# A change to a kernel

A Trainium2 kernel in Tile for eight cores. Each change is traced through the code before it is run; then its result is given, and at the end why.

## The inputs

From the reference program:

~~~python
kernel_name = 'mk_adaln_d1_jaxref_r8_1b26e7'
~~~

The reference program's inputs, by name, type and shape, before any split over the cores:

~~~text
L0_attn_x: bfloat16 [8, 1024, 128]
L0_attn_ln1_w: bfloat16 [6, 128]
L0_attn_ln1_b: bfloat16 [6, 128]
L0_attn_wq: bfloat16 [6, 128, 128]
L0_attn_wk: bfloat16 [6, 128, 128]
L0_attn_wv: bfloat16 [6, 128, 128]
L0_attn_wo: bfloat16 [6, 128, 128]
L0_attn_bo: bfloat16 [6, 128]
L0_attn_ln2_w: bfloat16 [6, 128]
L0_attn_ln2_b: bfloat16 [6, 128]
L0_attn_w1: bfloat16 [6, 128, 512]
L0_attn_w2: bfloat16 [6, 512, 128]
L0_ffn_w_gate: bfloat16 [352, 128]
L0_ffn_w_up: bfloat16 [352, 128]
L0_ffn_w_down: bfloat16 [128, 352]
L0_c: bfloat16 [8, 128]
L0_wmod: bfloat16 [128, 768]
~~~

## The kernel

This version passes the check below.

~~~python
from types import SimpleNamespace
import numpy as np
from concourse import mybir
F32 = mybir.dt.float32
F16 = mybir.dt.float16
BF16 = mybir.dt.bfloat16
I32 = mybir.dt.int32
F32R = mybir.dt.float32r
I16 = mybir.dt.int16
AF = mybir.ActivationFunctionType
OP = mybir.AluOpType
AX = mybir.AxisListType
ALL = ("core_a", "core_b", "hbm")
DEPTH = 6
LN_EPS = 1e-5
def input_shard_spec():
    return {"L0_attn_x": (ALL, None, None), "L0_c": (ALL, None)}
def _consts():
    ident = np.eye(128, dtype=np.float32)
    mask = np.kron(np.eye(8, dtype=np.float32), np.ones((16, 16), np.float32))
    c32 = np.concatenate([ident, mask], axis=1)
    cen = ident - np.float32(1.0 / 128.0)
    c16 = np.concatenate([ident, cen], axis=1).astype(np.float16)
    return c32, c16
def kernel(tc, ins, outs):
    nc = tc.nc
    V, S, G, T = nc.vector, nc.scalar, nc.gpsimd, nc.tensor
    ET = mybir.EngineType
    out = outs[0]
    x_in, c_in = ins["L0_attn_x"], ins["L0_c"]
    c32_np, c16_np = _consts()
    c32_d = nc.inline_tensor(c32_np, name="c32")
    c16_d = nc.inline_tensor(c16_np, name="c16")
    with (
        tc.sbuf_pool(name="const", bufs=1) as cp,
        tc.sbuf_pool(name="work", bufs=2) as wp,
        tc.sbuf_pool(name="wq", bufs=1) as wp1,
        tc.sbuf_pool(name="small", bufs=4) as sp,
        tc.psum_pool(name="res", bufs=1) as rp,
        tc.psum_pool(name="tp", bufs=2) as tpp,
        tc.psum_pool(name="gp", bufs=1) as gpp,
        tc.psum_pool(name="mm", bufs=3) as mp,
    ):
        def mm(out_, lhsT, rhs, start=True, stop=True):
            T.matmul(out_, lhsT, rhs, start=start, stop=stop, skip_group_check=True)
        c32 = cp.tile([128, 256], F32, name="c32s")
        c16 = cp.tile([128, 256], F16, name="c16s")
        x0 = cp.tile([128, 8, 128], BF16, name="x0")
        rows = cp.tile([30, 128], BF16, name="rows")
        wqkv = cp.tile([128, DEPTH, 3, 128], BF16, name="wqkv")
        wo_b = cp.tile([128, DEPTH, 128], BF16, name="wo_b")
        w1 = cp.tile([128, DEPTH, 512], BF16, name="w1")
        w2 = cp.tile([128, DEPTH, 4, 128], BF16, name="w2")
        wmod = cp.tile([128, 768], BF16, name="wmod")
        wf_b = cp.tile([128, 1120], BF16, name="wf_b")
        xv = x_in[0].rearrange("(p j) d -> p j d", p=128)
        crow = cp.tile([1, 128], BF16, name="crow")
        def lw(n, l0, l1):
            return ins["L0_attn_" + n][l0:l1].rearrange("l p d -> p l d")
        S.dma_start(out=crow[:], in_=c_in[:, :])
        S.dma_start(out=wmod[:, 0:256], in_=ins["L0_wmod"][:, 0:256])
        S.preload_act_table_set("natural_log_exp_and_others")
        S.dma_start(out=c16[:], in_=c16_d[:, :])
        S.dma_start(out=wmod[:, 256:768], in_=ins["L0_wmod"][:, 256:768])
        for i, n in enumerate(("ln1_w", "ln1_b", "ln2_w", "ln2_b", "bo")):
            G.dma_start(out=rows[6 * i:6 * i + 6, :], in_=ins["L0_attn_" + n][:, :])
        nc.sync.dma_start(out=x0[:, 0:4], in_=xv[:, 0:4])
        nc.sync.dma_start(out=x0[:, 4:8], in_=xv[:, 4:8])
        nc.sync.dma_start(out=c32[:], in_=c32_d[:, :])
        for i, n in ((1, "wk"), (0, "wq"), (2, "wv")):
            nc.sync.dma_start(out=wqkv[:, :, i], in_=lw(n, 0, 6))
        for l0, l1 in ((0, 1), (1, 6)):
            nc.sync.dma_start(out=w1[:, l0:l1], in_=lw("w1", l0, l1))
            nc.sync.dma_start(out=w2[:, l0:l1], in_=ins["L0_attn_w2"][l0:l1].rearrange("l (c p) d -> p l c d", p=128))
            if l0 == 0:
                nc.sync.dma_start(out=wo_b[:], in_=lw("wo", 0, 6))
        for i, n in enumerate(("w_gate", "w_up")):
            w = ins["L0_ffn_" + n]
            G.memset(wf_b[96:128, 384 * i + 256:384 * i + 384], 0.0)
            nc.sync.dma_start(out=wf_b[:, 384 * i:384 * i + 256].rearrange("p (c d) -> p c d", c=2),
                              in_=w[0:256, :].rearrange("(c p) d -> p c d", p=128))
            nc.sync.dma_start(out=wf_b[0:96, 384 * i + 256:384 * i + 384], in_=w[256:352, :])
        nc.sync.dma_start(out=wf_b[:, 768:1120], in_=ins["L0_ffn_w_down"][:, :])
        id32, mask = c32[:, 0:128], c32[:, 128:256]
        id16, cen = c16[:, 0:128], c16[:, 128:256]
        eps = cp.tile([128, 1], F32, name="eps")
        V.memset(eps[:], LN_EPS)
        ones_r = cp.tile([128, 128], F32, name="ones_r")
        V.memset(ones_r[:], 1.0)
        ones_b = cp.tile([128, 1], BF16, name="ones_b")
        V.memset(ones_b[:], 1.0)
        onesb2 = cp.tile([128, 128], BF16, name="onesb2")
        V.memset(onesb2[:], 1.0)
        rows16 = cp.tile([30, 128], F32, name="rows16")
        vec = cp.tile([128, 31], F32, name="vec")
        vecb = cp.tile([128, 31], BF16, name="vecb")
        idb = cp.tile([128, 128], BF16, name="idb")
        mask_r = cp.tile([128, 128], F32R, name="mask_r")
        cen_r = cp.tile([128, 128], F32R, name="cen_r")
        wo = cp.tile([128, DEPTH, 128], F32R, name="wo")
        w99 = cp.tile([128, DEPTH], F32, name="w99")
        bias = cp.tile([128, DEPTH, 6], F32, name="bias")
        wqk = cp.tile([128, DEPTH, 2, 128], F16, name="wqk")
        wv = cp.tile([128, DEPTH, 128], F32R, name="wv")
        w1f = cp.tile([128, DEPTH, 512], F16, name="w1f")
        w12 = cp.tile([128, DEPTH, 128], F16, name="w12")
        cc = cp.tile([128, DEPTH, 128], F32, name="cc")
        fb = cp.tile([128, DEPTH, 128], BF16, name="fb")
        def prep(l):
            t = {}
            def pool_a():
                t["sa"] = wp.tile([128, 384], F32R, name="sa")
                G.tensor_scalar(t["sa"][:], wqkv[:, l].rearrange("p a b -> p (a b)"), vec[:, 1 + l:2 + l], 1.0, OP.mult, OP.mult)
                t["bob"] = wp.tile([128, 128], BF16, name="bob")
                G.tensor_copy(t["bob"][:], vecb[:, 25 + l:26 + l].to_broadcast([128, 128]))
            def pool_b():
                t["s1"] = wp.tile([128, 512], F16, name="s1")
                G.tensor_scalar(t["s1"][:], w1[:, l], w99[:, l:l + 1], 1.0, OP.mult, OP.mult)
            def qkv_mm():
                t["pa"] = ps = mp.tile([128, 512], F32, tag="mm", name="pa")
                mm(ps[:, 0:384], cen_r[:], t["sa"][:])
                mm(ps[:, 384:385], wqkv[:, l, 0], vecb[:, 7 + l:8 + l])
                mm(ps[:, 385:386], wqkv[:, l, 2], vecb[:, 7 + l:8 + l])
                for c in range(4):
                    mm(ps[:, 386 + c:387 + c], w1[:, l, 128 * c:128 * c + 128], vecb[:, 19 + l:20 + l])
            def qk_ev():
                S.copy(wqk[:, l].rearrange("p a b -> p (a b)"), t["pa"][:, 0:256])
            def v_ev():
                ps = t["pa"]
                S.copy(bias[:, l], ps[:, 384:390])
                S.copy(wv[:, l], ps[:, 256:384])
                G.tensor_scalar(bias[:, l, 2:6], bias[:, l, 2:6], 0.99, 1.0, OP.mult, OP.mult)
                t["bv"] = wp.tile([128, 128], F32R, name="bv")
                G.tensor_copy(t["bv"][:], bias[:, l, 1:2].to_broadcast([128, 128]))
                t["cb"] = wp.tile([128, 4, 128], F16, name="cb")
                G.tensor_copy(t["cb"][:], bias[:, l, 2:6].unsqueeze(2).to_broadcast([128, 4, 128]))
            def w1_mm():
                t["pb"] = mp.tile([128, 512], F32, tag="mm", name="pb")
                mm(t["pb"][:], cen, t["s1"][:])
            def w1_ev():
                S.copy(w1f[:, l], t["pb"][:])
            def w1t_mm():
                t["pc"] = mp.tile([128, 1024], F16, tag="mm", name="pc")
                for c in range(4):
                    T.transpose(t["pc"][:, 128 * c:128 * c + 128], w1f[:, l, 128 * c:128 * c + 128], id16)
            def w1t_ev():
                t["w1T"] = wp.tile([128, 512], F16, name="w1T")
                S.copy(t["w1T"][:], t["pc"][:, 0:512])
            def w2_mm():
                t["pd"] = ps = gpp.tile([128, 512], F32, tag="g", name="pd")
                for c in range(4):
                    mm(ps[:, 0:128], t["w1T"][:, 128 * c:128 * c + 128], w2[:, l, c], c == 0, c == 3)
                for c in range(4):
                    mm(ps[:, 128:256], t["cb"][:, c], w2[:, l, c], c == 0, c == 3)
                mm(ps[:, 256:384], t["bv"][:], wo[:, l], True, False)
                mm(ps[:, 256:384], t["bob"][:], idb[:], False, True)
            def cc_ev():
                V.tensor_scalar(cc[:, l], t["pd"][:, 256:384], 0.125, None, OP.mult)
            def w12_ev():
                V.tensor_scalar(w12[:, l], t["pd"][:, 0:128], 0.01 / 0.99, None, OP.mult)
            def fb_ev():
                V.tensor_scalar(fb[:, l], t["pd"][:, 128:256], 0.01 / 0.99 / 128, None, OP.mult)
            def everything():
                for f in (pool_a, pool_b, qkv_mm, qk_ev, v_ev, w1_mm, w1_ev, w1t_mm, w1t_ev, w2_mm, cc_ev, w12_ev, fb_ev):
                    f()
            return SimpleNamespace(**{k: v for k, v in locals().items() if callable(v)})
        def moments(src, n):
            st = sp.tile([128, n, 6], F32, name="st")
            mv = sp.tile([128, n, 2], F32, name="mv")
            for j in range(n):
                V.bn_stats(st[:, j], src(j))
            for j in range(n):
                V.bn_aggr(mv[:, j], st[:, j])
            return mv
        def stats(src, n):
            mv = moments(src, n)
            return mv, rstd(mv, n)
        def rstd(mv, n):
            lnv = sp.tile([128, n], F32, name="lnv")
            S.activation(lnv[:], mv[:, :, 1], AF.Ln, bias=eps[:, 0:1])
            r = sp.tile([128, n], F32, name="r")
            S.activation(r[:], lnv[:], AF.Exp, scale=-0.5)
            return r
        def norm_act(dst, src, mv, r, n):
            nmr = sp.tile([128, n], F32, name="nmr")
            V.scalar_tensor_tensor(nmr[:], mv[:, :, 0], -1.0, r[:], OP.mult, OP.mult)
            for j in range(n):
                S.activation(dst(j), src(j), AF.Identity, bias=nmr[:, j:j + 1], scale=r[:, j:j + 1])
        res = [rp.tile([128, 4, 128], F32, name=f"res{h}") for h in range(2)]
        mod = cp.tile([128, 6, 128], F32, name="mod")
        sgb = cp.tile([128, 128], F16, name="sgb")
        hx = cp.tile([128, 8, 128], F32, name="hx")
        mv0, r0 = {}, {}
        def x0_stats(h):
            mv0[h] = moments(lambda j: x0[:, 4 * h + j], 4)
        def modulation():
            cps = mp.tile([128, 512], F32, tag="mm", name="cps")
            mm(cps[:, 0:1], crow[:], ones_b[0:1, :])
            V.tensor_copy(vec[:, 0:1], cps[:, 0:1])
            sg = cp.tile([128, 3], F32, name="sg")
            S.activation(sg[:, 0:1], vec[:, 0:1], AF.Exp, scale=-1.0)
            S.activation(sg[:, 1:2], sg[:, 0:1], AF.Ln, bias=1.0)
            S.activation(sg[:, 2:3], sg[:, 1:2], AF.Exp, scale=-1.0)
            return sg
        def modulation2(sg):
            V.tensor_scalar(sgb[:], ones_r[:], sg[:, 2:3], vec[:, 0:1], OP.mult, OP.mult)
            mps = mp.tile([128, 512], F32, tag="mm", name="mps")
            mm(mps[:, 0:128], sgb[:], wmod[:, 128:256])
            V.tensor_scalar(mod[:, 1], mps[:, 0:128], 1.0, None, OP.add)
            seed_sa()
        def seed_sa():
            for h in range(2):
                mm(res[h][:], sgb[:], wmod[:, 0:128].unsqueeze(1).to_broadcast([128, 4, 128]), True, True)
        def h_a(h):
            norm_act(lambda j: hx[:, 4 * h + j], lambda j: x0[:, 4 * h + j], mv0[h], r0[h], 4)
        def h_b(h):
            hb = hx[:, 4 * h:4 * h + 4]
            V.tensor_tensor(hb, hb, mod[:, 1].unsqueeze(1).to_broadcast([128, 4, 128]), OP.mult)
            V.tensor_tensor(res[h][:], res[h][:], hb, OP.add)
        def vectors():
            V.tensor_copy(rows16[:], rows[:])
            vps = gpp.tile([128, 512], F32, tag="g", name="vps")
            T.transpose(vps[:, 0:30], rows16[:], id32[0:30, 0:30])
            V.tensor_copy(vec[:, 1:31], vps[:, 0:30])
            V.tensor_copy(vecb[:, 1:31], vec[:, 1:31])
        def pool_consts():
            G.tensor_copy(cen_r[:], cen)
            G.tensor_copy(mask_r[:], mask)
            G.tensor_copy(idb[:], id16)
            G.tensor_scalar(w99[:], vec[:, 13:19], 0.99, 1.0, OP.mult, OP.mult)
        preps = [prep(l) for l in range(DEPTH)]
        def ln_T(nm):
            y = wp.tile([128, 8, 128], F16, name="y" + nm)
            yT = wp.tile([128, 8, 128], F16, name="yT" + nm)
            def half(h):
                for p in range(2):
                    a = 4 * h + 2 * p
                    src = res[h][:, 2 * p:2 * p + 2]
                    _, r = stats(lambda j: src[:, j], 2)
                    V.tensor_tensor(y[:, a:a + 2], src, r[:].unsqueeze(2).to_broadcast([128, 2, 128]), OP.mult)
                    tp = tpp.tile([128, 2, 128], F16, tag="tp", name="tp" + nm)
                    for j in range(2):
                        T.transpose(tp[:, j], y[:, a + j], id16)
                    V.tensor_copy(yT[:, a:a + 2], tp[:])
            return y, yT, half
        class LN:
            def __init__(self, nm):
                self.nm = nm
                self.y = [wp.tile([128, 4, 128], F16, name=f"y{nm}{h}") for h in range(2)]
                self.yT = [wp.tile([128, 4, 128], F16, name=f"yT{nm}{h}") for h in range(2)]
                self.r, self.tp, self.mv = {}, {}, {}
            def src(self, p):
                return res[p // 2][:, 2 * (p % 2):2 * (p % 2) + 2]
            def st(self, p, rs=True):
                self.mv[p] = moments(lambda j: self.src(p)[:, j], 2)
                if rs:
                    self.rs(p)
            def rs(self, p):
                self.r[p] = rstd(self.mv[p], 2)
            def tt(self, p):
                y = self.y[p // 2][:, 2 * (p % 2):2 * (p % 2) + 2]
                V.tensor_tensor(y, self.src(p), self.r[p][:].unsqueeze(2).to_broadcast([128, 2, 128]), OP.mult)
                tp = tpp.tile([128, 2, 128], F16, tag="tp", name="tp" + self.nm)
                for j in range(2):
                    T.transpose(tp[:, j], y[:, j], id16)
                self.tp[p] = tp
            def ev(self, p, act):
                (S.copy if act else V.tensor_copy)(self.yT[p // 2][:, 2 * (p % 2):2 * (p % 2) + 2], self.tp[p][:])
        def warm(n):
            t = mp.tile([128, 512], F32, tag="mm", name="warm")
            for _ in range(n):
                mm(t[:], id16, w1f[:, 0])
        def ln1_start(N):
            N.st(0)
            N.st(1)
        def ln1_mid(N):
            N.tt(0)
            N.tt(1)
            N.ev(0, True)
            N.ev(1, True)
        def attn(l, N, fill):
            ek = [wp.tile([128, 4, 128], BF16, name=f"ek{h}") for h in range(2)]
            qp, eq, sps, lns, lne, qs = {}, {}, {}, {}, {}, {}
            def k_mm(h):
                kp = mp.tile([128, 4, 128], F32, tag="mm", name="kp")
                for j in range(4):
                    mm(kp[:, j], N.yT[h][:, j], wqk[:, l, 1])
                S.activation(ek[h][:], kp[:], AF.Exp)
            def q_mm(h):
                qp[h] = mp.tile([128, 4, 128], F32, tag="mm", name="qps")
                mm(qp[h][:], wqk[:, l, 0], N.yT[h][:])
            def q_exp(h):
                eq[h] = wp.tile([128, 4, 128], F32R, name="eq")
                S.activation(eq[h][:], qp[h][:], AF.Exp, bias=bias[:, l, 0:1])
            def q_sum(h):
                sps[h] = tpp.tile([128, 512], F32, tag="tp", name="sps")
                mm(sps[h][:], mask_r[:], eq[h][:])
            def q_inv(h):
                lns[h] = wp.tile([128, 512], F32, name="lns")
                S.activation(lns[h][:], sps[h][:], AF.Ln)
                lne[h] = wp.tile([128, 4, 128], F32, name="lne")
                S.activation(lne[h][:].rearrange("p a b -> p (a b)"), lns[h][:], AF.Exp, scale=-1.0)
            def q_fin(h):
                qs[h] = wp.tile([128, 4, 128], F16, name="qs")
                V.tensor_tensor(qs[h][:], eq[h][:], lne[h][:], OP.mult)
            gt = None
            def alloc_g():
                nonlocal gt
                gt = gpp.tile([128, 512], F32, tag="g", name="gt")
            def g_mm(h):
                for j in range(4):
                    mm(gt[:, 0:128], N.y[h][:, j], ek[h][:, j], h + j == 0, h + j == 4)
                for j in range(4):
                    mm(gt[:, 128:129], ek[h][:, j], ones_b[:], False, h + j == 4)
            k_mm(0)
            q_mm(0)
            q_exp(0)
            fill("e0")
            N.ev(2, False)
            fill("e1")
            N.ev(3, False)
            fill("e2")
            k_mm(1)
            fill("k")
            q_mm(1)
            q_exp(1)
            q_sum(0)
            q_inv(0)
            alloc_g()
            g_mm(0)
            g_mm(1)
            gts = wp.tile([128, 128], F32R, name="gts")
            V.tensor_copy(gts[:], gt[:, 0:128])
            rs = sp.tile([128, 1], F32, name="rsk")
            V.reciprocal(rs[:], gt[:, 128:129])
            q_sum(1)
            q_inv(1)
            mm(gt[:, 256:384], wv[:, l], gts[:])
            cxs = wp.tile([128, 128], F32R, name="cxs")
            V.tensor_tensor(cxs[:], gt[:, 256:384], mask, OP.mult)
            mm(gt[:, 384:512], cxs[:], wo[:, l])
            fill("g0")
            q_fin(0)
            M = wp.tile([128, 128], F16, name="M")
            V.scalar_tensor_tensor(M[:], gt[:, 384:512], rs[:, 0:1], cc[:, l], OP.mult, OP.add)
            fill("g1")
            q_fin(1)
            for h in range(2):
                for j in range(4):
                    mm(res[h][:, j], qs[h][:, j], M[:], False, True)
            fill("g")
        def ffn(l, fill, last):
            L = LN("f")
            hp, hd = {}, {}
            def h_mm(h, c):
                hp[h, c] = gpp.tile([128, 512], F32, tag="g", name="hpg") if c == 3 else mp.tile([128, 512], F32, tag="mm", name="hp")
                mm(hp[h, c][:], w1f[:, l, 128 * c:128 * c + 128], L.yT[h][:])
            def relu(h, c, act):
                hd[h, c] = wp.tile([128, 512], F16, name="hd", bufs=4)
                b = bias[:, l, 2 + c:3 + c]
                if act:
                    S.activation(hd[h, c][:], hp[h, c][:], AF.Relu, bias=b)
                else:
                    V.tensor_scalar(hd[h, c][:], hp[h, c][:], b, 0.0, OP.add, OP.max)
            def o_mm(h, c):
                for j in range(4):
                    mm(res[h][:, j], hd[h, c][:, 128 * j:128 * j + 128], w2[:, l, c], False, True)
            def const_mm(h):
                mm(res[h][:], onesb2[:], fb[:, l].unsqueeze(1).to_broadcast([128, 4, 128]), False, True)
            def lin_mm(h):
                for j in range(4):
                    mm(res[h][:, j], L.yT[h][:, j], w12[:, l], False, True)
            L.st(0)
            L.st(1)
            L.st(2)
            warm(2)
            L.tt(0)
            L.tt(1)
            const_mm(0)
            fill("p0")
            L.ev(0, True)
            L.ev(1, True)
            L.st(3)
            L.tt(2)
            h_mm(0, 0)
            relu(0, 0, True)
            h_mm(0, 1)
            L.ev(2, False)
            L.tt(3)
            h_mm(0, 2)
            relu(0, 1, False)
            relu(0, 2, True)
            L.ev(3, False)
            lin_mm(0)
            h_mm(0, 3)
            o_mm(0, 0)
            relu(0, 3, False)
            o_mm(0, 1)
            const_mm(1)
            h_mm(1, 0)
            relu(1, 0, True)
            o_mm(0, 2)
            h_mm(1, 1)
            relu(1, 1, False)
            h_mm(1, 2)
            relu(1, 2, True)
            o_mm(0, 3)
            lin_mm(1)
            N = None if last else LN("a")
            h_mm(1, 3)
            relu(1, 3, True)
            if not last:
                N.st(0)
            o_mm(1, 0)
            if not last:
                N.st(1)
            o_mm(1, 1)
            o_mm(1, 2)
            o_mm(1, 3)
            if not last:
                fill("w")
                N.st(2)
                N.st(3)
                fill("w2")
                warm(3)
                N.tt(0)
                N.tt(1)
                N.ev(0, True)
                N.ev(1, True)
                N.tt(2)
                N.tt(3)
            return N
        def quant(dst, src, nb, bview, am_view, pool, nm, xe, re, dts):
            dt, sdt = dts
            it, em, cm = (I32, 0x7F800000, 1.5 * 2 ** 22) if dt is F32 else (I16, 0x7C00, 768.0)
            am = wp.tile([128, nb], F32, name="am" + nm)
            V.tensor_reduce(am[:], am_view, AX.X, OP.max, apply_absolute_value=True)
            yield
            rs = wp.tile([128, nb], F32, name="rs" + nm)
            V.tensor_scalar(rs[:], am[:], (1.0 + 2.0 ** -21) / 6.0, 1e-12, OP.mult, OP.max)
            yield
            V.reciprocal(rs[:], rs[:])
            sc = wp.tile([128, nb], sdt, name="sc" + nm)
            V.tensor_scalar(sc[:], am[:], 1.0 / 6.0, 1e-12, OP.mult, OP.max)
            yield
            xn = pool.tile([128, nb * 16], dt, name="xn" + nm)
            ct = pool.tile([128, nb * 16], dt, name="ct" + nm)
            xe[0].tensor_tensor(bview(xn, False), src, bview(rs, True), OP.mult)
            yield
            V.tensor_scalar(ct[:].bitcast(it), xn[:].bitcast(it), em, None, OP.bitwise_and)
            yield
            V.tensor_scalar(ct[:], ct[:], 1.0, cm, OP.max, OP.mult)
            yield
            re.tensor_tensor(xn[:], xn[:], ct[:], OP.add)
            yield
            re.tensor_tensor(xn[:], xn[:], ct[:], OP.subtract)
            yield
            xe[1].tensor_tensor(dst, bview(xn, False), bview(sc, True), OP.mult)
            yield
        wguT = cp.tile([128, 2, 352], F16, name="wguT")
        wdT = cp.tile([128, 3, 128], F16, name="wdT")
        wq16 = cp.tile([128, 6, 128], F16, name="wq16")
        wd16 = cp.tile([128, 352], F16, name="wd16")
        def kb(a):
            return lambda t, b: (t[:].rearrange("p (a b) -> p a b", a=a).unsqueeze(2).to_broadcast([128, a, 16, t.shape[1] // a])
                                 if b else t[:].rearrange("p (a k b) -> p a k b", a=a, k=16))
        def quant_gu(i):
            src = wf_b[:, 384 * i:384 * i + 384]
            return quant(wq16[:, 3 * i:3 * i + 3].rearrange("p a (k b) -> p a k b", k=16),
                  src.rearrange("p (a b k) -> p a k b", a=3, k=16), 24, kb(3),
                  src.rearrange("p (b k) -> p b k", k=16), wp1, "w", (G, G), G, (F32, F32))
        def quant_d():
            src = wf_b[:, 768:1120]
            return quant(wd16[:].rearrange("p (a k b) -> p a k b", a=1, k=16), src.rearrange("p (a b k) -> p a k b", a=1, k=16),
                  22, kb(1), src.rearrange("p (b k) -> p b k", k=16), wp1, "d", (G, G), G, (F32, F32))
        def quant_T():
            for i in range(2):
                tp = mp.tile([128, 1024], F16, tag="mm", name="tpw")
                for c in range(3):
                    n = 128 if c < 2 else 96
                    T.transpose(tp[:, 128 * c:128 * c + n], wq16[0:n, 3 * i + c, :], id16[0:n, 0:n])
                V.tensor_copy(wguT[:, i].rearrange("p (k b) -> p b k", k=16), tp[:, 0:352].rearrange("p (b k) -> p b k", k=16))
            tp = mp.tile([128, 1024], F16, tag="mm", name="tpw")
            for c in range(3):
                n = 128 if c < 2 else 96
                T.transpose(tp[0:n, 128 * c:128 * c + 128], wd16[:, 128 * c:128 * c + n], id16)
            V.tensor_copy(wdT[:, 0:2].rearrange("p a b -> p (a b)"), tp[:, 0:256])
            V.tensor_copy(wdT[0:96, 2, :], tp[0:96, 256:384])
        def rest_of_mod():
            for i in (2, 3, 4, 5):
                mps_ = mp.tile([128, 512], F32, tag="mm", name="mps2")
                mm(mps_[:, 0:128], sgb[:], wmod[:, 128 * i:128 * i + 128])
                V.tensor_scalar(mod[:, i], mps_[:, 0:128], 1.0 if i == 4 else 0.0, None, OP.add)
            for k, i in enumerate((2, 5)):
                sgn = wp.tile([128, 128], F32, name="sgn")
                mag = wp.tile([128, 128], F32, name="mag")
                V.tensor_scalar(sgn[:], mod[:, i], 0.0, 2.0, OP.is_ge, OP.mult)
                V.scalar_tensor_tensor(mag[:], mod[:, i], -1.0, mod[:, i], OP.mult, OP.max)
                V.tensor_scalar(mag[:], mag[:], 0.25, None, OP.max)
                V.scalar_tensor_tensor(gates[:, k], sgn[:], -1.0, mag[:], OP.add, OP.mult)
        gates = cp.tile([128, 2, 128], F32, name="gates")
        q0, q1, q2 = quant_gu(0), quant_gu(1), quant_d()
        def take(g, n=None):
            def go():
                for _ in g if n is None else range(n):
                    if n is not None:
                        next(g)
            return go
        q0, q1, q2 = quant_gu(0), quant_gu(1), quant_d()
        def first_prep():
            preps[1].w1_mm()
            preps[1].w1_ev()
            preps[2].pool_b()
        extra = {(0, "g"): [rest_of_mod], (0, "k"): [preps[0].w2_mm, preps[0].cc_ev, preps[0].w12_ev, preps[0].fb_ev, first_prep], (1, "k"): [take(q0, 4)], (2, "k"): [take(q0), take(q1, 4)],
                 (3, "k"): [take(q1), take(q2, 4)], (4, "k"): [take(q2)], (5, "k"): [quant_T]}
        def inter(*gens):
            gens = list(gens)
            while gens:
                for g in list(gens):
                    if next(g, g) is g:
                        gens.remove(g)
        outs_sb = [cp.tile([128, 2, 128], BF16, name=f"outs_sb{q}") for q in range(4)]
        every = [cp.tile([128, 8, 256], BF16, name=f"every{q}") for q in range(4)]
        x1 = [cp.tile([128, 2, 128], F32, name=f"x1_{q}") for q in range(4)]
        hh = [cp.tile([128, 2, 128], F32, name=f"hh{q}") for q in range(4)]
        h2q = [cp.tile([128, 2, 352], BF16, name=f"h2q{q}") for q in range(4)]
        def bc2(t):
            return t.unsqueeze(1).to_broadcast([128, 2, 128])
        def q_view(t, b):
            return (t[:].rearrange("p (a b) -> p a b", a=2).unsqueeze(2).to_broadcast([128, 2, 16, t.shape[1] // 2])
                    if b else t[:].rearrange("p (a k b) -> p a k b", a=2, k=16))
        mvs, rds = {}, {}
        def x1_q(q):
            src = res[q // 2][:, 2 * (q % 2):2 * (q % 2) + 2]
            V.tensor_tensor(x1[q][:], src, bc2(gates[:, 0]), OP.mult)
        def x0_q(q):
            V.tensor_tensor(x1[q][:], x1[q][:], x0[:, 2 * q:2 * q + 2], OP.add)
        def mom_q(q):
            mvs[q] = moments(lambda j: x1[q][:, j], 2)
            rds[q] = rstd(mvs[q], 2)
        def norm_dve(q):
            for j in range(2):
                V.scalar_tensor_tensor(hh[q][:, j], x1[q][:, j], mvs[q][:, j, 0:1], mod[:, 4], OP.subtract, OP.mult)
                yield
            for j in range(2):
                V.scalar_tensor_tensor(hh[q][:, j], hh[q][:, j], rds[q][:, j:j + 1], mod[:, 3], OP.mult, OP.add)
                yield
        def norm_a(q):
            norm_act(lambda j: hh[q][:, j], lambda j: x1[q][:, j], mvs[q], rds[q], 2)
        def norm_b(q):
            V.tensor_tensor(hh[q][:], hh[q][:], bc2(mod[:, 4]), OP.mult)
            G.tensor_tensor(hh[q][:], hh[q][:], bc2(mod[:, 3]), OP.add)
        def up_q(q, xe):
            hq = wp.tile([128, 2, 128], F16, name="hq")
            yield from quant(hq[:].rearrange("p a (k b) -> p a k b", k=16), hh[q][:].rearrange("p a (b k) -> p a k b", k=16),
                             16, q_view, hh[q][:].rearrange("p a (b k) -> p (a b) k", k=16), wp, "h", xe, V, (F32, F16))
            tp = tpp.tile([128, 1024], F16, tag="tp", name="tph")
            for j in range(2):
                T.transpose(tp[:, 128 * j:128 * j + 128], hq[:, j], id16)
            hqT = wp.tile([128, 256], F16, name="hqT")
            S.copy(hqT[:], tp[:, 0:256])
            h2 = wp.tile([128, 2, 352], F32, name=f"h2_{q % 2}")
            gu[q] = h2
            for j in range(2):
                gp = mp.tile([128, 512], F32, tag="mm", name="gp")
                mm(gp[:, 0:352], hqT[:, 128 * j:128 * j + 128], wguT[:, 0])
                sl = wp.tile([128, 352], F32, name=f"sl{q % 2}{j}")
                S.activation(sl[:], gp[:, 0:352], AF.Silu)
                up = mp.tile([128, 512], F32, tag="mm", name="up")
                mm(up[:, 0:352], hqT[:, 128 * j:128 * j + 128], wguT[:, 1])
                us = wp.tile([128, 352], F32, name=f"us{q % 2}{j}")
                S.copy(us[:], up[:, 0:352])
                G.tensor_tensor(h2[:, j], sl[:], us[:], OP.mult)
            yield
        gu = {}
        def h2_q(q, xe):
            h2 = gu[q]
            yield from quant(h2q[q][:].rearrange("p a (k b) -> p a k b", k=16), h2[:].rearrange("p a (k b) -> p a k b", k=16),
                             44, q_view, h2[:].rearrange("p a (k b) -> p a b k", k=16), wp, "g", xe, V, (F16, BF16))
        ops = {}
        def down_q(q):
            h2T = wp.tile([128, 3, 256], BF16, name="h2T")
            for c in range(3):
                n = 128 if c < 2 else 96
                tp = tpp.tile([128, 1024], BF16, tag="tp", name="tpg")
                for j in range(2):
                    T.transpose(tp[0:n, 128 * j:128 * j + 128], h2q[q][:, j, 128 * c:128 * c + n], idb[:])
                (V.tensor_copy if c == 1 and q == 3 else S.copy)(h2T[0:n, c], tp[0:n, 0:256])
            ops[q] = op = mp.tile([128, 2, 128], F32, tag="mm", name="op")
            for j in range(2):
                for c in range(3):
                    n = 128 if c < 2 else 96
                    mm(op[:, j], h2T[0:n, c, 128 * j:128 * j + 128], wdT[0:n, c], c == 0, c == 2)
        def out_q(q, cc_):
            t2 = wp.tile([128, 2, 128], F32, name="t2")
            V.tensor_tensor(t2[:], ops[q][:], bc2(gates[:, 1]), OP.mult)
            V.tensor_tensor(outs_sb[q][:], t2[:], x1[q][:], OP.add)
            cc_.remote_dma_broadcast_einops(every[q][:], outs_sb[q][:].rearrange("p a b -> p (a b)"), remote_sem=cc_.sems[q],
                                            repeat="R p f -> S p R f")
        def store_q(q, cc_):
            cc_.wait_inc(cc_.sems[q], 16, acquire=[every[q][:]])
            nc.sync.dma_start(out=out[:, :, :].rearrange("r (p j) d -> p r j d", p=128)[:, :, 2 * q:2 * q + 2],
                              in_=every[q][:].rearrange("p r (j d) -> p r j d", j=2))
        with tc.manual_schedule(engines={ET.PE, ET.Activation, ET.DVE, ET.Pool}):
            x0_stats(0)
            sg_ = modulation()
            r0[0] = rstd(mv0[0], 4)
            x0_stats(1)
            r0[1] = rstd(mv0[1], 4)
            h_a(0)
            h_a(1)
            modulation2(sg_)
            vectors()
            pool_consts()
            preps[0].pool_a()
            preps[0].pool_b()
            G.tensor_copy(wo[:], wo_b[:])
            preps[1].pool_a()
            preps[1].pool_b()
            N = LN("a")
            h_b(0)
            N.st(0)
            N.st(1)
            h_b(1)
            preps[0].qkv_mm()
            preps[0].qk_ev()
            preps[0].v_ev()
            N.tt(0)
            N.tt(1)
            N.st(2)
            N.st(3)
            N.ev(0, True)
            N.ev(1, True)
            preps[0].w1_mm()
            preps[0].w1_ev()
            N.tt(2)
            N.tt(3)
            preps[0].w1t_mm()
            preps[0].w1t_ev()
            for l in range(DEPTH):
                ready = preps[l]
                cur = preps[l + 1] if l + 1 < DEPTH else None
                far = preps[l + 2] if l + 2 < DEPTH else None
                def fill(point):
                    if cur:
                        if point == "g0":
                            cur.qkv_mm()
                        elif point == "g1":
                            cur.v_ev()
                            cur.qk_ev()
                        elif point == "g":
                            cur.w1t_mm()
                        elif point == "p0":
                            cur.w1t_ev()
                            if far:
                                far.pool_a()
                            if l + 3 < DEPTH:
                                preps[l + 3].pool_b()
                        elif point == "w2":
                            cur.w2_mm()
                    if far and point == "w":
                        far.w1_mm()
                        far.w1_ev()
                    if l:
                        if point == "e0":
                            ready.cc_ev()
                        elif point == "e1":
                            ready.w12_ev()
                        elif point == "e2":
                            ready.fb_ev()
                    for f in extra.get((l, point), ()):
                        f()
                attn(l, N, fill)
                N = ffn(l, fill, l + 1 == DEPTH)
            def seq(*gens):
                for g in gens:
                    yield from g
            def once(f, *args):
                f(*args)
                yield
            for f, q in ((x1_q, 0), (x1_q, 1), (x0_q, 0), (x0_q, 1), (mom_q, 0), (mom_q, 1), (x1_q, 2), (x1_q, 3)):
                f(q)
            inter(norm_dve(0), norm_dve(1))
            for f, q in ((x0_q, 2), (x0_q, 3), (mom_q, 2), (mom_q, 3)):
                f(q)
            S.preload_act_table_set("silu_and_others")
            norm_a(2)
            norm_a(3)
            g0, g1 = up_q(0, (V, V)), up_q(1, (V, V))
            for _ in range(6):
                next(g0), next(g1)
            norm_b(2)
            norm_b(3)
            inter(g0, g1)
            inter(up_q(2, (V, V)), up_q(3, (V, V)))
            with tc.collective(replica_groups=[list(range(8))], shared_outs=[e[:] for e in every], sems=4) as cx:
                inter(h2_q(0, (V, V)), h2_q(1, (V, V)))
                down_q(0)
                down_q(1)
                b, c = h2_q(2, (V, V)), h2_q(3, (V, V))
                order = (b, b, lambda: out_q(0, cx), b, b, c, b, lambda: out_q(1, cx), b, c, b, c, b, c, b)
                for g in order:
                    g() if callable(g) else next(g)
                down_q(2)
                inter(c)
                down_q(3)
                out_q(2, cx)
                out_q(3, cx)
                for q in range(4):
                    store_q(q, cx)
~~~

## The check

Each version is built for the chip and then run in the instruction-level simulator with its race detector on. The run must end, and the outputs must be finite and agree with the reference within bounds. A version can fail by a data race, a semaphore race, a deadlock, NaN or inf, wrong values, a read of memory that it has not written, or a refusal by the build. The simulator fills memory that was never written with NaN and refuses most reads of bytes that still belong to an earlier tile. Tile gives a tile its slot at its first write; tiles of one tag take their slots in the order in which the code first writes them, while other ready work may be reordered; a deadlock over slots is found when the kernel is built.

## Change 1, to the kernel above

~~~diff
--- before.py
+++ after.py
@@ -13,6 +13,7 @@
 ALL = ("core_a", "core_b", "hbm")
 DEPTH = 6
 LN_EPS = 1e-5
+LIMIT = 66.0
 def input_shard_spec():
     return {"L0_attn_x": (ALL, None, None), "L0_c": (ALL, None)}
 def _consts():
@@ -229,20 +230,6 @@
             G.tensor_copy(idb[:], id16)
             G.tensor_scalar(w99[:], vec[:, 13:19], 0.99, 1.0, OP.mult, OP.mult)
         preps = [prep(l) for l in range(DEPTH)]
-        def ln_T(nm):
-            y = wp.tile([128, 8, 128], F16, name="y" + nm)
-            yT = wp.tile([128, 8, 128], F16, name="yT" + nm)
-            def half(h):
-                for p in range(2):
-                    a = 4 * h + 2 * p
-                    src = res[h][:, 2 * p:2 * p + 2]
-                    _, r = stats(lambda j: src[:, j], 2)
-                    V.tensor_tensor(y[:, a:a + 2], src, r[:].unsqueeze(2).to_broadcast([128, 2, 128]), OP.mult)
-                    tp = tpp.tile([128, 2, 128], F16, tag="tp", name="tp" + nm)
-                    for j in range(2):
-                        T.transpose(tp[:, j], y[:, a + j], id16)
-                    V.tensor_copy(yT[:, a:a + 2], tp[:])
-            return y, yT, half
         class LN:
             def __init__(self, nm):
                 self.nm = nm
@@ -270,14 +257,6 @@
             t = mp.tile([128, 512], F32, tag="mm", name="warm")
             for _ in range(n):
                 mm(t[:], id16, w1f[:, 0])
-        def ln1_start(N):
-            N.st(0)
-            N.st(1)
-        def ln1_mid(N):
-            N.tt(0)
-            N.tt(1)
-            N.ev(0, True)
-            N.ev(1, True)
         def attn(l, N, fill):
             ek = [wp.tile([128, 4, 128], BF16, name=f"ek{h}") for h in range(2)]
             qp, eq, sps, lns, lne, qs = {}, {}, {}, {}, {}, {}
@@ -430,6 +409,97 @@
                 N.tt(2)
                 N.tt(3)
             return N
+        sq = wp1.tile([128, DEPTH, 2, 128], BF16, name="sq")
+        bound = cp.tile([128, 3 * DEPTH + 1], F32, name="bound")
+        flag = cp.tile([1, 1], I32, name="flag")
+        def bound_sq():
+            G.tensor_tensor(sq[:], wqk[:], wqk[:], OP.mult)
+        def bound_mm():
+            bp = mp.tile([128, 512], F32, tag="mm", name="bp")
+            for l in range(DEPTH):
+                for i in range(2):
+                    mm(bp[:, 2 * l + i:2 * l + i + 1], sq[:, l, i], ones_b[:])
+            S.activation(bound[:, 0:12], bp[:, 0:12], AF.Ln, scale=128.0)
+            S.activation(bound[:, 0:12], bound[:, 0:12], AF.Exp, scale=0.5)
+            S.activation(bound[:, 12:18], bias[:, :, 0], AF.Abs)
+            bq = bound[:, 0:12].rearrange("p (l i) -> p l i", i=2)[:, :, 0]
+            G.tensor_tensor(bq, bq, bound[:, 12:18], OP.add)
+        def bound_max():
+            V.tensor_reduce(bound[:, 18:19], bound[:, 0:12], AX.X, OP.max)
+            bt = tpp.tile([128, 512], F32, tag="tp", name="bt")
+            T.transpose(bt[0:1, 0:128], bound[:, 18:19], id32)
+            V.tensor_reduce(bound[0:1, 12:13], bt[0:1, 0:128], AX.X, OP.max)
+            V.tensor_scalar(flag[:], bound[0:1, 12:13], LIMIT, None, OP.is_lt)
+        def true_max_layers():
+            seed_sa()
+            for h in range(2):
+                V.tensor_tensor(res[h][:], res[h][:], hx[:, 4 * h:4 * h + 4], OP.add)
+            for l in range(DEPTH):
+                true_max_attn(l)
+                ffn(l, lambda point: None, True)
+        def true_max_attn(l):
+            N = LN("a")
+            for p in range(4):
+                N.st(p)
+                N.tt(p)
+                N.ev(p, True)
+            ek = [wp.tile([128, 4, 128], BF16, name=f"ek{h}") for h in range(2)]
+            km = sp.tile([128, 4], F32, name="km")
+            kT = []
+            for h in range(2):
+                kT.append(mp.tile([128, 512], F32, tag="mm", name="kT"))
+                mm(kT[h][:], wqk[:, l, 1], N.yT[h][:])
+                V.tensor_reduce(km[:, h:h + 1], kT[h][:], AX.X, OP.max)
+            V.tensor_tensor(km[:, 2:3], km[:, 0:1], km[:, 1:2], OP.max)
+            V.tensor_scalar(km[:, 3:4], km[:, 2:3], -1.0, None, OP.mult)
+            for h in range(2):
+                eT = wp.tile([128, 4, 128], BF16, tag="yTf0", name="eT")
+                S.activation(eT[:].rearrange("p a b -> p (a b)"), kT[h][:], AF.Exp, bias=km[:, 3:4])
+                tp = tpp.tile([128, 4, 128], BF16, tag="tp", name="tpk")
+                for j in range(4):
+                    T.transpose(tp[:, j], eT[:, j], idb[:])
+                V.tensor_copy(ek[h][:], tp[:])
+            gt = gpp.tile([128, 512], F32, tag="g", name="gt")
+            for h in range(2):
+                for j in range(4):
+                    mm(gt[:, 0:128], N.y[h][:, j], ek[h][:, j], h + j == 0, h + j == 4)
+                for j in range(4):
+                    mm(gt[:, 128:129], ek[h][:, j], ones_b[:], False, h + j == 4)
+            gts = wp.tile([128, 128], F32R, name="gts")
+            V.tensor_copy(gts[:], gt[:, 0:128])
+            rs = sp.tile([128, 1], F32, name="rsk")
+            V.reciprocal(rs[:], gt[:, 128:129])
+            mm(gt[:, 256:384], wv[:, l], gts[:])
+            cxs = wp.tile([128, 128], F32R, name="cxs")
+            V.tensor_tensor(cxs[:], gt[:, 256:384], mask, OP.mult)
+            mm(gt[:, 384:512], cxs[:], wo[:, l])
+            M = wp.tile([128, 128], F16, name="M")
+            V.scalar_tensor_tensor(M[:], gt[:, 384:512], rs[:, 0:1], cc[:, l], OP.mult, OP.add)
+            bd = wp.tile([128, 128], F32, tag="bv", name="bd")
+            V.tensor_scalar(bd[:], id32, bias[:, l, 0:1], None, OP.mult)
+            for h in range(2):
+                qt = mp.tile([128, 4, 128], F32, tag="mm", name="qt")
+                for j in range(4):
+                    mm(qt[:, j], N.yT[h][:, j], wqk[:, l, 0], True, False)
+                    mm(qt[:, j], ones_r[:], bd[:], False, True)
+                qm = wp.tile([128, 32], F32, name="qm")
+                e = wp.tile([128, 32, 16], F32, tag="lns", name="qe")
+                qv = qt[:].rearrange("p a (b k) -> p (a b) k", k=16)
+                V.tensor_reduce(qm[:], qv, AX.X, OP.max)
+                V.tensor_tensor(e[:], qv, qm[:].unsqueeze(2).to_broadcast([128, 32, 16]), OP.subtract)
+                S.activation(e[:], e[:], AF.Exp)
+                V.tensor_reduce(qm[:], e[:], AX.X, OP.add)
+                V.reciprocal(qm[:], qm[:])
+                qn = wp.tile([128, 4, 128], F16, tag="qs", name="qn")
+                V.tensor_tensor(qn[:].rearrange("p a (b k) -> p (a b) k", k=16), e[:],
+                                qm[:].unsqueeze(2).to_broadcast([128, 32, 16]), OP.mult)
+                tp = tpp.tile([128, 4, 128], F16, tag="tp", name="tpq")
+                for j in range(4):
+                    T.transpose(tp[:, j], qn[:, j], id16)
+                qs = wp.tile([128, 4, 128], F16, name="qs")
+                V.tensor_copy(qs[:], tp[:])
+                for j in range(4):
+                    mm(res[h][:, j], qs[:, j], M[:], False, True)
         def quant(dst, src, nb, bview, am_view, pool, nm, xe, re, dts):
             dt, sdt = dts
             it, em, cm = (I32, 0x7F800000, 1.5 * 2 ** 22) if dt is F32 else (I16, 0x7C00, 768.0)
@@ -499,7 +569,6 @@
                 V.tensor_scalar(mag[:], mag[:], 0.25, None, OP.max)
                 V.scalar_tensor_tensor(gates[:, k], sgn[:], -1.0, mag[:], OP.add, OP.mult)
         gates = cp.tile([128, 2, 128], F32, name="gates")
-        q0, q1, q2 = quant_gu(0), quant_gu(1), quant_d()
         def take(g, n=None):
             def go():
                 for _ in g if n is None else range(n):
@@ -511,8 +580,12 @@
             preps[1].w1_mm()
             preps[1].w1_ev()
             preps[2].pool_b()
+        def load_flag():
+            nonlocal safe
+            safe = nc.values_load(flag[:], engines=[ET.PE, ET.Activation, ET.DVE, ET.Pool], min_val=0, max_val=1)
+        safe = None
         extra = {(0, "g"): [rest_of_mod], (0, "k"): [preps[0].w2_mm, preps[0].cc_ev, preps[0].w12_ev, preps[0].fb_ev, first_prep], (1, "k"): [take(q0, 4)], (2, "k"): [take(q0), take(q1, 4)],
-                 (3, "k"): [take(q1), take(q2, 4)], (4, "k"): [take(q2)], (5, "k"): [quant_T]}
+                 (3, "k"): [take(q1), take(q2, 4)], (4, "k"): [take(q2)], (5, "k"): [quant_T], (5, "e0"): [bound_sq], (5, "g"): [bound_mm], (5, "p0"): [bound_max, load_flag]}
         def inter(*gens):
             gens = list(gens)
             while gens:
@@ -564,11 +637,11 @@
             for j in range(2):
                 gp = mp.tile([128, 512], F32, tag="mm", name="gp")
                 mm(gp[:, 0:352], hqT[:, 128 * j:128 * j + 128], wguT[:, 0])
-                sl = wp.tile([128, 352], F32, name=f"sl{q % 2}{j}")
+                sl = wp.tile([128, 352], F32, name=f"sl{q % 2}{j}", bufs=1)
                 S.activation(sl[:], gp[:, 0:352], AF.Silu)
                 up = mp.tile([128, 512], F32, tag="mm", name="up")
                 mm(up[:, 0:352], hqT[:, 128 * j:128 * j + 128], wguT[:, 1])
-                us = wp.tile([128, 352], F32, name=f"us{q % 2}{j}")
+                us = wp.tile([128, 352], F32, name=f"us{q % 2}{j}", bufs=1)
                 S.copy(us[:], up[:, 0:352])
                 G.tensor_tensor(h2[:, j], sl[:], us[:], OP.mult)
             yield
@@ -672,12 +745,8 @@
                         f()
                 attn(l, N, fill)
                 N = ffn(l, fill, l + 1 == DEPTH)
-            def seq(*gens):
-                for g in gens:
-                    yield from g
-            def once(f, *args):
-                f(*args)
-                yield
+            with tc.If(safe == 0):
+                true_max_layers()
             for f, q in ((x1_q, 0), (x1_q, 1), (x0_q, 0), (x0_q, 1), (mom_q, 0), (mom_q, 1), (x1_q, 2), (x1_q, 3)):
                 f(q)
             inter(norm_dve(0), norm_dve(1))
~~~

### Trace

1. The diff, hunk by hunk.
 - `LIMIT = 66.0` is a new constant.
 - `ln_T`, `ln1_start` and `ln1_mid` are removed.
 - New tiles: `sq` (wp1, BF16 [128,6,2,128]), `bound` (F32 [128,19]) and `flag` (I32 [1,1]).
 - New functions: `bound_sq` (Pool), `bound_mm` (PE, Activation and Pool; one `mm` bank), `bound_max` (DVE and PE; one `tp` bank).
 - `true_max_layers` and `true_max_attn` are a second path over `res`, with tags `mm`, `tp`, `g`, `yTf0`, `bv`, `lns`, `qs` and the new `km`, `qm`.
 - One duplicate `q0, q1, q2` line goes.
 - `load_flag` reads `flag` into registers of PE, Activation, DVE and Pool. `extra` gains (5,"e0"), (5,"g") and (5,"p0").
 - `sl..` and `us..` become bufs=1. `seq` and `once` go; `tc.If(safe == 0)` is added.

2. Removed code. `ln_T`, `ln1_start`, `ln1_mid`, `seq` and `once` have no caller in the printed kernel; the layer norms for `attn` and `ffn` go through `LN`. No instruction and no wait leaves with them. The first `q0, q1, q2` generators were never advanced, and a generator body does nothing before its first `next`. Closed.

3. Space. `sq` adds 6·2·128·2 = 3072 bytes per partition, `bound` 76, `flag` 4, `qm` 2·128, `km` 4·16, before padding. The eight tags `sl00..sl11` and `us00..us11` each lose one buffer of 352·4 = 1408 bytes, 11264 in all. The reused tags do not grow: `qe` is 32·16·4 = 2048, equal to `lns`; `bd` is 512, equal to `bv`; `qn` is 1024, equal to `qs`; `eT` is 1024, equal to `yTf0`. SBUF use falls. PSUM stays at 2+2+1+3 = 8 banks, since no pool changes.

4. Is one buffer for `sl`/`us` enough? `sl00` is written for q=0 and again for q=2. Its only reader is `G.tensor_tensor(h2[:, j], sl[:], us[:], OP.mult)`, issued in the same trip. The q=2 write on Activation waits for that Pool read, and that read needs no later Activation instruction. It costs overlap only.

5. Who writes what `bound_sq` reads? It reads all of `wqk` at (5,"e0"). Layer 0 is written by `preps[0].qk_ev()` before the loop; layers 1 to 5 by `cur.qk_ev()` at "g1" of l=0 to 4. All six precede l=5. `bias` likewise is filled by `v_ev` for every layer. Pool reads SBUF only here, and F16 in with BF16 out is within one elementwise instruction.

6. `bound_mm` at (5,"g"). Twelve matmuls write columns 0 to 11 of `bp`, each with start. The Trainium skill's PSUM page says a first matmul clears bits of the bank, not data, so earlier columns remain. Each column is one matmul, so nothing needs accumulation afterwards. Activation reads columns 0:12, all written. `bq` has step 2 and 6 elements, matching `bound[:, 12:18]`. Pool touches only SBUF. The `mm` tag has three slots and the earlier `qps` and `kp` have readers already issued. This closes.

7. `bound_max` at (5,"p0"). First the operands: `bound[:, 18:19]` is [128,1], and its transpose by `id32` gives [1,128], the shape of `bt[0:1, 0:128]`. `bound[0:1, 12:13]` and `flag` are written before the load. The shapes hold.

8. Which slots does tag `tp` have at that point? The pool is `tc.psum_pool(name="tp", bufs=2)`. In l=5 attention `sps[0]` and `sps[1]` are the last users, and each is finished by the Ln in `q_inv`. Then `ffn` runs `L.tt(0)` and `L.tt(1)`. Each executes `tp = tpp.tile([128, 2, 128], F16, tag="tp", ...)` and two transposes into it. So slot A holds tp(0) and slot B holds tp(1). Their readers are `L.ev(0, True)` and `L.ev(1, True)`, which are `S.copy`. The text order is `L.tt(0)`, `L.tt(1)`, `const_mm(0)`, `fill("p0")`, `L.ev(0, True)`, `L.ev(1, True)`. Thus `bt` is a third tile of the tag while both slots are still owed a read.

9. Does the third tile merely wait a little? Without `load_flag`, PE would stop at `T.transpose(bt...)`, Activation would run on to `L.ev(0, True)`, and slot A would come free. A suspicion resting on `bt` alone would therefore close.

10. The next entry of the same list is `load_flag`: `nc.values_load(flag[:], engines=[ET.PE, ET.Activation, ET.DVE, ET.Pool], ...)`. It puts a read of `flag` on Activation, ahead of `L.ev(0, True)`. All four engines lie inside `tc.manual_schedule(engines={ET.PE, ET.Activation, ET.DVE, ET.Pool})`, so the code's order is the order on each. The chain is then:
 - Activation's load waits for `V.tensor_scalar(flag[:], ...)`.
 - That DVE write follows `V.tensor_reduce(bound[0:1, 12:13], bt[0:1, 0:128], ...)`, which waits for the PE transpose into `bt`.
 - The transpose waits for slot A, hence for `S.copy` in `L.ev(0, True)`.
 - That copy stands behind the load on Activation.
 The chain returns to its start.

11. Can another line break the cycle? `far` and `cur` are None at l=5, so nothing else runs at p0. Slot B does not help: `L.ev(1, True)` is on Activation as well, behind the same load. Earlier layers have no entry that takes a `tp` slot at p0. The cycle depends on no data value and no timing.

12. Remaining places, briefly. In `true_max_attn` each `N.tt(p)` is followed by its `N.ev(p, True)`, so at most two `tp` tiles live. Its `mm` tag holds two `kT`, then `qt`. `qn` and `qs` alternate over two slots, with readers already issued. Each `qt[:, j]` group opens and closes before the next start, so cleared bits lose no partial sum. `safe` is assigned at p0 of l=5, before `tc.If`. No earlier failure shows there.

13. Weighing. The bound arithmetic, the space and the fallback path close as printed. The circular wait of step 10 is met on every schedule that keeps the written order on Activation, and it involves slots of tag `tp`, so it would be found at the build before any value is computed. The forecast is a deadlock.

Verdict before the run: it deadlocks (chance of passing: 9 in 100).

### Result

The version deadlocked.

~~~text
concourse.bass_interp.DeadlockException: Deadlock detected!
Tile bt_2255 (needed by I-2256, InstMatmult from kernel.py::430) is waiting for a slot of tag 'tp' of pool 'tp' (bufs=2); all of that tag's slots are held by tpf_2246, tpf_2250.
If the tiles on a line above must be live at the same time, raise bufs= for their tag or give some of them another tag.
Core 0, ins I-2257, InstTensorReduce from kernel.py::431 deadlocked waiting for instruction I-2256, InstMatmult from kernel.py::430 to complete in instruction I-2257
Core 0, ins I-2258, InstTensorScalarPtr from kernel.py::432 deadlocked waiting for instruction I-2257, InstTensorReduce from kernel.py::431 to complete in instruction I-2258
Core 0, ins I-2260, InstTensorLoad from kernel.py::585 deadlocked waiting for instruction I-2258, InstTensorScalarPtr from kernel.py::432 to complete in instruction I-2260
Core 0, ins I-2261, InstTensorLoad from kernel.py::585 deadlocked waiting for instruction I-2258, InstTensorScalarPtr from kernel.py::432 to complete in instruction I-2261
Core 0, ins I-2262, InstTensorLoad from kernel.py::585 deadlocked waiting for instruction I-2256, InstMatmult from kernel.py::430 to start in instruction I-2262
Core 0, ins I-2266, InstRegisterAlu from kernel.py::585 deadlocked waiting for instruction I-2262, InstTensorLoad from kernel.py::585 to start in instruction I-2266
Core 0, ins I-2268, InstRegisterAlu from kernel.py::585 deadlocked waiting for instruction I-2262, InstTensorLoad from kernel.py::585 to start in instruction I-2268
Core 0, ins I-2268, InstRegisterAlu from kernels/tile_
~~~

## Trying a fix

Step 10 found this cycle: I-2256 is the transpose into bt_2255, tpf_2246 and tpf_2250 are the tiles of step 8, and the I-2260 to I-2262 loads are `load_flag`. The message is cut off. `bound_max` must precede both `L.tt` calls, so it joins `bound_mm` at "g".

~~~diff
--- before.py
+++ after.py
@@ -586,5 +586,5 @@
         safe = None
         extra = {(0, "g"): [rest_of_mod], (0, "k"): [preps[0].w2_mm, preps[0].cc_ev, preps[0].w12_ev, preps[0].fb_ev, first_prep], (1, "k"): [take(q0, 4)], (2, "k"): [take(q0), take(q1, 4)],
-                 (3, "k"): [take(q1), take(q2, 4)], (4, "k"): [take(q2)], (5, "k"): [quant_T], (5, "e0"): [bound_sq], (5, "g"): [bound_mm], (5, "p0"): [bound_max, load_flag]}
+                 (3, "k"): [take(q1), take(q2, 4)], (4, "k"): [take(q2)], (5, "k"): [quant_T], (5, "e0"): [bound_sq], (5, "g"): [bound_mm, bound_max], (5, "p0"): [load_flag]}
         def inter(*gens):
             gens = list(gens)
~~~

At "g" the older `tp` tiles are the two `sps`, whose Ln reads already stand earlier on Activation, so `bt` gets a slot. Its DVE reader then precedes the ffn tiles, and every load at "p0" waits only for earlier work. No tile or byte is added. The remaining risk is a fault the deadlock hid, in `tc.If`, the register load or the fallback arm, none of which has been built to the end; that risk is moderate. Chance of passing: 85 in 100.

The patched version passed the check.

The run confirms that the build no longer stops and the outputs agree; the patched version was not run on a chip, and no hunk was tested alone. The patch cures the fault: `bound_max` now stands ahead of `L.st(0)` to `L.tt(1)` in the code, and `load_flag` stays at "p0". "`bound_max` must precede both `L.tt` calls" is too strong: `bound_max` and `load_flag` could both follow `L.ev(1, True)`. No second place needs mending.

## Why change 1 failed

While both slots are still owed a read, a third tile of a two-slot tag waits for the last read of an earlier one. Under `tc.manual_schedule` that read cannot pass an instruction written before it on its own engine. Before the change, "p0" wrote no "tp" tile and loaded no register, so nothing written ahead of `L.ev(0, True)` on Activation needed a third slot.

On a chip. The build stops while the instructions are being ordered, so no program exists and nothing reaches a chip.

The trace in hindsight. Step 10 decided it, resting on step 8. Step 9 rightly separated the shortage of slots, which alone would clear, from the load that makes it a ring. Step 6 named only `kp` and `qps` as earlier "mm" tiles and left out the three `tpw` tiles of `quant_T`, whose DVE copies are already issued. The message confirms the slot holders and the waits from the transpose to the loads; that `S.copy` stands behind Activation's load is read from the code, since the printed message is cut off before any line on it. The patched version supports steps 2 to 7 at build and in simulation; whether the arm under `safe == 0` was taken is not shown. No second fault appeared.

To carry over. When a new tile and a register load that depends on it are placed between a tag's writes and its reads in a manual schedule, count the tag's live tiles there. If they hold every slot, check that a reader which frees one of the slots does not wait for that load, whether by its data or by its place on its own engine.
